# A change to a kernel

A Trainium2 kernel in raw Bass. Each change is traced through the code before it is run; then its result is given, and at the end why.

## The inputs

The reference program's inputs, by name, type and shape:

~~~text
x: float32 [64, 128, 64]
adj: float32 [64, 128, 128]
L0_gnn_W1: float32 [150, 64]
L0_gnn_b1: float32 [64]
L0_gnn_W2: float32 [64, 64]
L0_gnn_b2: float32 [64]
L1_gnn_weight: float32 [4, 1, 64, 64]
L1_gnn_bias: float32 [1, 1, 64]
~~~

## The kernel

This version passes the check below.

~~~python
import numpy as np
import concourse.bass as bass
from concourse import mybir
from contextlib import ExitStack
B, N, F = 64, 128, 64
NRBF = 150
LOG2 = float(np.log(2.0))
EPS = 1e-5
TILES = N // 2
OCT = 8
OCTETS = TILES // OCT
CAPS = [56, 38, 34, 30, 28, 26, 24, 24, 24, 22, 22, 22, 20, 20, 20, 18,
        20, 18, 18, 18, 18, 18, 16, 16, 18, 18, 16, 16, 16, 16, 16, 16,
        16, 16, 16, 14, 14, 14, 14, 14, 14, 14, 14, 14, 14, 14, 14, 14,
        14, 14, 14, 14, 14, 14, 14, 12, 14, 14, 14, 14, 14, 14, 14, 12]
GROUPS = B // 8
SLOTMAX = 64
ORDER = [3, 2, 4, 5, 6, 7, 1, 0]
LEVELS = []
ITEMS = 0
for o in ORDER:
    caps = CAPS[OCT * o:OCT * o + OCT]
    for lev in range(caps[0] // 2):
        live = sum(c > 2 * lev for c in caps)
        LEVELS.append((o, lev, live, ITEMS))
        ITEMS += live
UB = 8
BI = UB * OCT
NBLK = -(-ITEMS // BI)
assert ITEMS == NBLK * BI
UNITS = NBLK * UB
UC = OCT * 128
SORT_AHEAD = 16
PARTS = 6
PROWS = UB * 2 * PARTS
ONES = 96
KROWS = ONES + 3
KCH = 3
DMAX = 3.0
ZMAX = 40.0
PMAX = 2.0 ** 60
GBLK = N // (2 * UB)
GSTEPS = UB
LTB = 16
GR = 8
OCTET_END = {o: max(at + live for p, _, live, at in LEVELS if p == o) for o in ORDER}
DZ_ALL = 8 + 3 + OCTETS
def runs_of_unit(q):
    out = []
    for o, lev, live, at in LEVELS:
        a, b = max(at, OCT * q), min(at + live, OCT * q + OCT)
        if a < b:
            out.append((a - OCT * q, b - a, OCT * o + a - at, lev == 0, o))
    return out
def build(nc, x, adj, W1, b1, W2, b2, WL, biasL, c_e, c_f, out):
    f32, bf16, i32 = mybir.dt.float32, mybir.dt.bfloat16, mybir.dt.int32
    ALU = mybir.AluOpType
    ACT = mybir.ActivationFunctionType
    AX = mybir.AxisListType
    ctx = ExitStack()
    with ctx:
        def sb(name, shape, dt=f32):
            return ctx.enter_context(nc.sbuf_tensor(name, shape, dt))
        def pb(name, shape, dt=f32):
            return ctx.enter_context(nc.psum_tensor(name, shape, dt))
        def sem(name):
            return ctx.enter_context(nc.semaphore(name))
        V = sb("V", [128, TILES, N])
        LT = sb("LT", [128, B, N])
        PR = sb("PR", [128, TILES, 128])
        X = sb("X", [128, B, F])
        SRT = sb("SRT", [128, TILES, SLOTMAX])
        D = sb("D", [128, NBLK * BI, 2])
        BUF = sb("BUF", [128, 2, OCT, UB * 2 * PARTS], bf16)
        PT = sb("PT", [128, 2, UC], bf16)
        r1 = sb("r1", [128, BI, 2])
        dd = sb("dd", [128, BI, 2])
        dl = sb("dl", [128, BI, 2])
        e = sb("e", [128, 2, UC])
        t = sb("t", [128, UC])
        h = sb("h", [128, 2, UC])
        y = sb("y", [128, 2, UC])
        junk = sb("junk", [128, UC])
        ce = sb("ce", [128, KCH * UB * 128], mybir.dt.uint16)
        cf = sb("cf", [128, 1 + 128 + 64 + 128])
        identb = sb("identb", [128, 128], bf16)
        ident2 = sb("ident2", [128, 128])
        w1bd = sb("w1bd", [128, KCH, 128])
        w2bd = sb("w2bd", [128, 128])
        w1abs = sb("w1abs", [128, 128])
        b1c = sb("b1c", [128, 1])
        b2c = sb("b2c", [128, 1])
        b2p = sb("b2p", [128, 1])
        wl = sb("wl", [128, 4, 2 * F])
        biasr = sb("biasr", [128, F])
        cols = sb("cols", [128, 8])
        diag = sb("diag", [64, 64])
        C1 = sb("C1", [128, F])
        deg = sb("deg", [128, B])
        dinv = sb("dinv", [128, B])
        dinv2 = sb("dinv2", [128, B])
        enz = sb("enz", [128, B])
        mhalf = sb("mhalf", [128, B])
        stage = sb("stage", [128, 2, 4, 128])
        ie = sb("ie", [128, 4, 128])
        zc = sb("zc", [128, 8])
        okc = sb("okc", [128, OCTETS])
        okz = sb("okz", [128, 10])
        flagc = sb("flagc", [128, 8])
        flag = sb("flag", [1, 1], i32)
        onec = sb("onec", [128, 1])
        nl2 = sb("nl2", [128, 1])
        def small(buf, k, n=1):
            piece = buf[:, 512 * k:512 * (k + n)]
            return piece.rearrange("p (n b c) -> p n b c", n=n, b=GR) if n > 1 else \
                piece.rearrange("p (b c) -> p b c", b=GR)
        ef, hf, yf = (w[:, :, :].rearrange("p k m -> p (k m)") for w in (e, h, y))
        x1s = small(hf, 0, 2)
        x1t = hf[:, 1024:2048].rearrange("p (k b i) -> p k b i", k=2, b=GR // 2)
        b2s, xb = small(yf, 0, 2), small(yf, 2, 2)
        b3s = small(ef, 0, 2)
        xc1, xc2 = small(ef, 2), small(ef, 3)
        sq1, sq2 = small(t, 0), small(t, 1)
        v, b1s = small(junk, 0), small(junk, 1)
        v3 = PR[:, 0:4, :].rearrange("p k n -> p (k n)").rearrange("p (b c) -> p b c", b=GR)
        stf = stage[:, :, :, :].rearrange("p k g i -> p (k g i)")
        half, v2 = small(stf, 0), small(stf, 1)
        sm = sb("sm", [128, 2, GR])
        vs = sb("vs", [128, 2, GR])
        rs = sb("rs", [128, 2, GR])
        E = ce[:, :].bitcast(bf16).rearrange("p (c u m) -> p c u m", c=KCH, u=UB)
        kbias = cf[:, 0:1]
        ident = cf[:, 1:129]
        fold2 = cf[:, 129:193]
        ncap = cf[:, 193:321]
        e0, t0, h0, tq, phi0 = (cols[:, n:n + 1] for n in range(5))
        adj_o = adj.rearrange("b (o r i) j -> b o r i j", r=OCT, i=2)
        VG = PR[:, 0:OCT, :]
        LNP = V[:, :, :].rearrange("p a n -> p (a n)").rearrange("p (b i) -> p b i", b=B)
        Z0 = pb("Z0", [128, UC])
        Z1 = pb("Z1", [128, UC])
        Z2 = pb("Z2", [128, UC])
        PTPf = pb("PTPf", [128, 512])
        PTP = PTPf[:, :].bitcast(bf16)
        PM = pb("PM", [128, 512])
        QF = Z0[:, :].rearrange("p (b a c) -> p b a c", b=GR, a=2)
        QT = Z1[:, 0:512].rearrange("p (b i) -> p b i", b=GR // 2)
        Q3 = Z1[:, 512:1024].rearrange("p (b c) -> p b c", b=GR)
        Q2 = Z2[:, 0:512].rearrange("p (b c) -> p b c", b=GR)
        Q1 = Z2[:, 512:1024].rearrange("p (b c) -> p b c", b=GR)
        QO = PM[:, :].rearrange("p (b c) -> p b c", b=GR)
        names = """s_adjv s_adjn s_x s_cst s_w s_zero s_ones s_ident s_setA s_setP s_setD
                   s_arg s_e s_z1 s_t s_h s_z2 s_y s_p s_run s_mx s_mr s_sorted s_gath s_split
                   s_gp s_ptt s_pt s_deg s_d s_stage s_ltt s_ltev s_lt s_chk s_flp s_fl
                   s_lnp s_fold s_v s_ln s_x1 s_xt s_xte s_b3 s_b3e s_b2 s_b2e s_b1 s_b1e s_o s_fin s_out
                   s_rs s_gx s_ch s_gch s_hf s_u1 s_u1b s_xbp s_sq1 s_sq2 s_vs1 s_vs2 s_rs1 s_rs2 s_xc1 s_xc2 s_q3 s_b3c s_b2c s_wl2 s_l2 s_l1 s_l0 s_b2v s_b1v s_sf s_rdy s_wl s_dz g_load g_d g_split g_tr g_pt g_arg g_e g_z g_zb g_sp g_ab g_t g_l g_h g_acc g_ch g_parts s_parts g_done
                   s_vs s_b3h s_xb s_op""".split()
        S = {n: sem(n) for n in names}
        s_adjv = [sem(f"s_adjv{k}") for k in range(OCTETS)]
        s_adjn = [sem(f"s_adjn{k}") for k in range(8)]
        block = ctx.enter_context(nc.Block())
        @block.sync
        def _(sp):
            def rows(n):
                for i2 in range(2):
                    src = adj_o[:, ORDER[n], :, i2, :]
                    sp.dma_start(V[64 * i2:64 * i2 + 64, OCT * ORDER[n]:OCT * ORDER[n] + OCT, :], src)\
                        .then_inc(s_adjv[n], 16)
            rows(0)
            sp.dma_start(cf[:, :], c_f).then_inc(S["s_cst"], 16)
            sp.dma_start(ce[0:KROWS, 0:UB * 128], c_e[:, 0:UB * 128]).then_inc(S["s_cst"], 16)
            sp.wait_ge(S["s_zero"], 1)
            for a in range(2):
                sp.dma_start(w1bd[64 * a:64 * a + 64, 0, 64 * a:64 * a + 64], W1[0:64, :]).then_inc(S["s_w"], 16)
                sp.dma_start(w2bd[64 * a:64 * a + 64, 64 * a:64 * a + 64], W2).then_inc(S["s_w"], 16)
                sp.dma_start(b1c[64 * a:64 * a + 64, :], b1.rearrange("(f a) -> f a", a=1)).then_inc(S["s_w"], 16)
                sp.dma_start(b2c[64 * a:64 * a + 64, :], b2.rearrange("(f a) -> f a", a=1)).then_inc(S["s_w"], 16)
            for n in range(1, OCTETS):
                rows(n)
            for g in range(8):
                sp.dma_start(LT[:, 8 * g:8 * g + 8, :], adj[8 * g:8 * g + 8, :, :].rearrange("b i j -> i b j"))\
                    .then_inc(s_adjn[g], 16)
            sp.dma_start(X[:, :, :], x.rearrange("b i c -> i b c")).then_inc(S["s_x"], 16)
            for a in range(2):
                sp.dma_start(wl[64 * a:64 * a + 64, :, 64 * a:64 * a + 64], WL.rearrange("k a c o -> (a c) k o"))\
                    .then_inc(S["s_wl"], 16)
                for c in range(1, KCH):
                    k = min(64, NRBF - 64 * c)
                    sp.dma_start(w1bd[64 * a:64 * a + k, c, 64 * a:64 * a + 64], W1[64 * c:64 * c + k, :])\
                        .then_inc(S["s_wl"], 16)
            sp.dma_start(biasr[:, :], biasL.rearrange("a b o -> (a b) o").broadcast_to([128, F]))\
                .then_inc(S["s_wl"], 16)
            sp.dma_start(ce[0:KROWS, UB * 128:], c_e[:, UB * 128:]).then_inc(S["s_wl"], 16)
            sp.wait_ge(S["s_fl"], 1)
            general = sp.value_load(flag[0:1, 0:1])
            with sp.If(general != 0):
                with sp.Fori(0, OCTETS) as o:
                    sp.wait_ge(S["g_acc"], GSTEPS * GBLK * o + 1)
                    for i2 in range(2):
                        sp.dma_start(VG[64 * i2:64 * i2 + 64, :, :], adj_o[:, o, :, i2, :])\
                            .then_inc(S["g_load"], 16)
            for g in range(8):
                sp.wait_ge(S["s_fin"], g + 1)
                sp.dma_start(out[8 * g:8 * g + 8, :, :].rearrange("b i c -> i b c"), X[:, 8 * g:8 * g + 8, :])\
                    .then_inc(S["s_out"], 16)
            sp.wait_ge(S["s_out"], 8 * 16)
        @block.scalar
        def _(act):
            act.preload_act_table_set("natural_log_exp_and_others")
            act.wait_ge(S["s_cst"], 32)
            act.wait_ge(S["s_w"], 8 * 16)
            nc.scalar.activation(e0, kbias, ACT.Exp).then_inc(S["s_setA"], 1)
            act.wait_ge(S["s_setP"], 3)
            nc.scalar.activation(t0, PM[:, 2:3], ACT.Exp, bias=b1c[:, :]).then_inc(S["s_setA"], 1)
            act.wait_ge(S["s_setA"], 2)
            nc.scalar.activation(h0, t0, ACT.Ln, bias=1.0).then_inc(S["s_setA"], 1)
            act.wait_ge(S["s_setP"], 4)
            act.wait_ge(S["s_setD"], 3)
            nc.scalar.activation(tq, PM[:, 3:4], ACT.Exp, bias=b2p[:, :]).then_inc(S["s_setA"], 1)
            act.wait_ge(S["s_setA"], 4)
            nc.scalar.activation(phi0, tq, ACT.Ln, bias=1.0).then_inc(S["s_setA"], 1)
            def exp_rbf(q, k):
                act.wait_ge(S["s_arg"], q + 1)
                nc.scalar.activation(e[:, k, :], Z0[:, :], ACT.Exp).then_inc(S["s_e"], 1)
            def exp_z1(q, k):
                act.wait_ge(S["s_z1"], q + 1)
                act.wait_ge(S["s_h"], q) if not isinstance(q, int) or q else None
                nc.scalar.activation(t[:, :], Z1[:, :], ACT.Exp, bias=b1c[:, :]).then_inc(S["s_t"], 1)
            def ln_z1(q, k):
                act.wait_ge(S["s_t"], q + 1)
                nc.scalar.activation(h[:, k, :], t[:, :], ACT.Ln, bias=1.0).then_inc(S["s_h"], 1)
            def exp_z2(q, k, wait=True):
                act.wait_ge(S["s_z2"], q + 1)
                if wait:
                    act.wait_ge(S["s_p"], q - 1)
                nc.scalar.activation(y[:, k, :], Z2[:, :], ACT.Exp, bias=b2p[:, :]).then_inc(S["s_y"], 1)
            for q in range(4):
                exp_rbf(q, q % 2)
                if q >= 1:
                    exp_z1(q - 1, (q - 1) % 2)
                if q >= 3:
                    exp_z2(q - 3, (q - 3) % 2, wait=False)
                if q >= 1:
                    ln_z1(q - 1, (q - 1) % 2)
            exp_rbf(4, 0)
            exp_z1(3, 1)
            exp_z2(1, 1, wait=False)
            ln_z1(3, 1)
            exp_rbf(5, 1)
            exp_z1(4, 0)
            exp_z2(2, 0)
            ln_z1(4, 0)
            with act.Fori(3, UNITS // 2) as m:
                for k in range(2):
                    exp_rbf(2 * m + k, k)
                    exp_z1(2 * m + k - 1, 1 - k)
                    exp_z2(2 * m + k - 3, 1 - k)
                    ln_z1(2 * m + k - 1, 1 - k)
            exp_z1(UNITS - 1, 1)
            exp_z2(UNITS - 3, 1)
            ln_z1(UNITS - 1, 1)
            exp_z2(UNITS - 2, 0)
            exp_z2(UNITS - 1, 1)
            def logs(g):
                nc.scalar.activation(LNP[:, GR * g:GR * g + GR, :].rearrange("p b i -> p i b"),
                                     PR[:, :, :].rearrange("p t (i b) -> p (t i) b", i=2)[:, :, GR * g:GR * g + GR],
                                     ACT.Ln).then_inc(S["s_lnp"], 1)
            act.wait_ge(S["s_p"], UNITS)
            for g in range(8):
                logs(g)
            act.wait_ge(S["s_fl"], 1)
            general = act.value_load(flag[0:1, 0:1])
            with act.If(general != 0):
                with act.Fori(0, OCTETS * GBLK * GSTEPS) as m:
                    for c in range(KCH):
                        act.wait_ge(S["g_arg"], KCH * m + c + 1)
                        nc.scalar.activation(e[:, 0, :], Z0[:, :], ACT.Exp).then_inc(S["g_e"], 1)
                    for layer in range(2):
                        act.wait_ge(S["g_ab"], 2 * m + layer + 1)
                        nc.scalar.activation(t[:, :], y[:, 0, :], ACT.Exp, scale=-1.0).then_inc(S["g_t"], 1)
                        act.wait_ge(S["g_t"], 2 * m + layer + 1)
                        nc.scalar.activation(h[:, 1, :], t[:, :], ACT.Ln, bias=1.0).then_inc(S["g_l"], 1)
                act.wait_ge(S["g_done"], 1)
            act.wait_ge(S["s_fl"], 1)
            for g in range(-2, GROUPS + 2):
                k = g % 2
                if 0 <= g < GROUPS:
                    act.wait_ge(S["s_xt"], g + 1)
                    nc.scalar.activation(x1t[:, k, :, :], QT, ACT.Copy).then_inc(S["s_xte"], 1)
                if g + 2 < GROUPS:
                    act.wait_ge(S["s_fold"], g + 3)
                    if g + 2 >= 1:
                        act.wait_ge(S["s_u1"], g + 2)
                    nc.scalar.activation(half, QF[:, :, 0, :], ACT.Copy).then_inc(S["s_hf"], 1)
                if 0 <= g < GROUPS:
                    act.wait_ge(S["s_q3"], g + 1)
                    if g >= 2:
                        act.wait_ge(S["s_b1v"], g - 1)
                    nc.scalar.activation(b3s[:, k, :, :], Q3, ACT.Copy).then_inc(S["s_b3c"], 1)
                if g + 2 < GROUPS:
                    act.wait_ge(S["s_xc1"], g + 3)
                    if g + 2 >= 1:
                        act.wait_ge(S["s_vs1"], g + 2)
                    nc.scalar.activation(sq1, xc1, ACT.Square).then_inc(S["s_sq1"], 1)
                if 0 <= g < GROUPS:
                    act.wait_ge(S["s_l2"], g + 1)
                    if g >= 2:
                        act.wait_ge(S["s_xb"], g - 1)
                    nc.scalar.activation(b2s[:, k, :, :], Q2, ACT.Copy).then_inc(S["s_b2c"], 1)
                if 0 <= g - 1 < GROUPS:
                    act.wait_ge(S["s_xc2"], g)
                    if g - 1 >= 1:
                        act.wait_ge(S["s_vs2"], g - 1)
                    nc.scalar.activation(sq2, xc2, ACT.Square).then_inc(S["s_sq2"], 1)
        @block.tensor
        def _(pe):
            def mm(o, w, r, start=True, stop=True):
                return nc.tensor.matmul(o, w, r, start=start, stop=stop)
            def setup():
                pe.wait_ge(S["s_w"], 8 * 16)
                pe.wait_ge(S["s_setD"], 2)
                mm(PM[:, 0:1], w2bd[:, :], nl2[:, :]).then_inc(S["s_setP"], 1)
                mm(PM[:, 1:2], w1abs[:, :], onec[:, :]).then_inc(S["s_setP"], 1)
                pe.wait_ge(S["s_setA"], 1)
                pe.wait_ge(S["s_setD"], 4)
                mm(PM[:, 2:3], w1bd[:, 0, :], e0).then_inc(S["s_setP"], 1)
                pe.wait_ge(S["s_setA"], 3)
                mm(PM[:, 3:4], w2bd[:, :], h0).then_inc(S["s_setP"], 1)
                pe.wait_ge(S["s_setD"], 5)
                mm(PM[:, 64:128], ncap[0:64, :], diag[:, :]).then_inc(S["s_setP"], 1)
            def args(q, u, k, first=False):
                if not first:
                    pe.wait_ge(S["s_e"], q)
                for c in range(2):
                    last = mm(Z0[:, 512 * c:512 * c + 512], E[0:KROWS, 0, u, :],
                              PT[0:KROWS, k, 512 * c:512 * c + 512])
                last.then_inc(S["s_arg"], 1)
            def layer1(q, u):
                pe.wait_ge(S["s_e"], q + 1)
                pe.wait_ge(S["s_t"], q)
                for c in range(2):
                    last = mm(Z1[:, 512 * c:512 * c + 512], w1bd[:, 0, :], e[:, u % 2, 512 * c:512 * c + 512])
                last.then_inc(S["s_z1"], 1)
            def layer2(q, u):
                pe.wait_ge(S["s_h"], q + 1)
                pe.wait_ge(S["s_y"], q)
                for c in range(2):
                    last = mm(Z2[:, 512 * c:512 * c + 512], w2bd[:, :], h[:, u % 2, 512 * c:512 * c + 512])
                last.then_inc(S["s_z2"], 1)
            def transpose_block(bk, k):
                pe.wait_ge(S["s_split"], bk + 1)
                for r in range(OCT):
                    last = nc.tensor.transpose(PTP[0:PROWS, 128 * r:128 * r + 128], BUF[:, k, r, :], identb[:, :])
                last.then_inc(S["s_ptt"], 1)
            def transpose_lap(n, k):
                pe.wait_ge(S["s_stage"], n + 1)
                pe.wait_ge(S["s_ltev"], n)
                for g in range(4):
                    last = nc.tensor.transpose(PM[:, 128 * g:128 * g + 128], stage[:, k, g, :], ident)
                last.then_inc(S["s_ltt"], 1)
            setup()
            pe.wait_ge(S["s_ident"], 2)
            pe.wait_ge(S["s_ones"], 1)
            transpose_block(0, 0)
            pe.wait_ge(S["s_pt"], 1)
            args(0, 0, 0, first=True)
            def block_body(bk, k, first=False, last=False, lap=True):
                for u in range(UB):
                    q = UB * bk + u
                    if lap and u in (3, 7):
                        transpose_lap(2 * (bk - 1) + (u == 7), int(u == 7))
                    if u == 4 and not last:
                        transpose_block(bk + 1, 1 - k)
                    if u < UB - 1:
                        args(q + 1, u + 1, k)
                    elif not last:
                        pe.wait_ge(S["s_pt"], bk + 2)
                        args(q + 1, 0, 1 - k)
                    layer1(q, u)
                    if not (first and u < 2):
                        layer2(q - 2, u)
            block_body(0, 0, first=True, lap=False)
            pe.wait_ge(S["s_setD"], 6)
            for bk in range(1, NBLK):
                block_body(bk, bk % 2, last=bk == NBLK - 1)
            layer2(UNITS - 2, 0)
            layer2(UNITS - 1, 1)
            pe.wait_ge(S["s_chk"], 1)
            mm(PM[0:1, 0:1], flagc[:, 7:8], onec[:, :]).then_inc(S["s_flp"], 1)
            pe.wait_ge(S["s_lnp"], GROUPS)
            pe.wait_ge(S["s_lt"], LTB)
            pe.wait_ge(S["s_wl2"], 1)
            pe.wait_ge(S["s_fl"], 1)
            general = pe.value_load(flag[0:1, 0:1])
            with pe.If(general != 0):
                with pe.Fori(0, OCTETS * GBLK) as n:
                    pe.wait_ge(S["g_split"], n + 1)
                    for r in range(OCT):
                        last = nc.tensor.transpose(PTP[0:PROWS, 128 * r:128 * r + 128], BUF[:, 0, r, :], identb[:, :])
                    last.then_inc(S["g_tr"], 1)
                    pe.wait_ge(S["g_pt"], n + 1)
                    for u in range(GSTEPS):
                        m = GSTEPS * n + u
                        pe.wait_ge(S["g_acc"], m + 1)
                        for c in range(KCH):
                            if c:
                                pe.wait_ge(S["g_e"], KCH * m + c)
                            for a in range(2):
                                last = mm(Z0[:, 512 * a:512 * a + 512], E[0:KROWS, c, u, :],
                                          PT[0:KROWS, 0, 512 * a:512 * a + 512])
                            last.then_inc(S["g_arg"], 1)
                            pe.wait_ge(S["g_e"], KCH * m + c + 1)
                            for a in range(2):
                                last = mm(Z1[:, 512 * a:512 * a + 512], w1bd[:, c, :], e[:, 0, 512 * a:512 * a + 512],
                                          start=c == 0, stop=c == KCH - 1)
                        last.then_inc(S["g_z"], 1)
                        pe.wait_ge(S["g_h"], m + 1)
                        for a in range(2):
                            last = mm(Z2[:, 512 * a:512 * a + 512], w2bd[:, :], h[:, 0, 512 * a:512 * a + 512])
                        last.then_inc(S["g_z"], 1)
                pe.wait_ge(S["g_done"], 1)
            def fold(g):
                if g >= 1:
                    pe.wait_ge(S["s_hf"], g)
                    pe.wait_ge(S["s_sf"], g)
                for b in range(GR):
                    last = nc.tensor.transpose(QF[:, b, :, :].rearrange("p a c -> p (a c)"), LNP[:, GR * g + b, :],
                                               ident)
                last.then_inc(S["s_fold"], 1)
            def term(o, g, w, what):
                for b in range(0, GR, 2):
                    last = mm(o[:, b:b + 2, :], x1t[:, g % 2, b // 2, :], wl[:, w, :], stop=what is None)
                    if what is not None:
                        mm(o[:, b, :], LT[:, GR * g + b, :], what[:, b, :], start=False, stop=False)
                        last = mm(o[:, b + 1, :], LT[:, GR * g + b + 1, :], what[:, b + 1, :], start=False)
                return last
            for g in range(-2, GROUPS + 1):
                k = g % 2
                if 0 <= g < GROUPS:
                    pe.wait_ge(S["s_x1"], g + 1)
                    for b in range(0, GR, 2):
                        last = nc.tensor.transpose(QT[:, b // 2, :],
                                                   x1s[:, k, b:b + 2, :].rearrange("p b c -> p (b c)"), ident)
                    last.then_inc(S["s_xt"], 1)
                if g + 2 < GROUPS:
                    fold(g + 2)
                if 0 <= g - 1 < GROUPS:
                    pe.wait_ge(S["s_b2c"], g)
                    term(Q1, g - 1, 1, b2s[:, 1 - k, :, :]).then_inc(S["s_l1"], 1)
                if 0 <= g < GROUPS:
                    pe.wait_ge(S["s_xte"], g + 1)
                    term(Q3, g, 3, None).then_inc(S["s_q3"], 1)
                if 0 <= g - 1 < GROUPS:
                    pe.wait_ge(S["s_b1v"], g)
                    if g - 1 >= 1:
                        pe.wait_ge(S["s_o"], g - 1)
                    term(QO, g - 1, 0, b1s).then_inc(S["s_l0"], 1)
                if 0 <= g < GROUPS:
                    pe.wait_ge(S["s_b3c"], g + 1)
                    term(Q2, g, 2, b3s[:, k, :, :]).then_inc(S["s_l2"], 1)
        @block.vector
        def _(dve):
            V_ = nc.vector
            chain = [0]
            def link(ins):
                chain[0] += 1
                ins.then_inc(S["s_ch"], 1)
                dve.wait_ge(S["s_ch"], chain[0])
            V_.memset(nl2[:, :], -LOG2)
            V_.memset(onec[:, :], 1.0).then_inc(S["s_setD"], 1)
            def sort(first):
                if first % OCT == 0:
                    dve.wait_ge(s_adjv[first // OCT], 32)
                pair = [OCT * ORDER[n // OCT] + n % OCT for n in (first, first + 1)]
                rounds = max(-(-CAPS[a] // 8) for a in pair)
                for k in range(rounds):
                    for a in pair:
                        last = V_.max(SRT[:, a, 8 * k:8 * k + 8], V[:, a, :])
                    if k < rounds - 1:
                        link(last)
                        for a in pair:
                            mr = V_.match_replace(V[:, a, :], SRT[:, a, 8 * k:8 * k + 8], V[:, a, :], 0.0)
                        link(mr)
                last.then_inc(S["s_sorted"], 1)
            for n in range(0, OCT, 2):
                sort(n)
            dve.wait_ge(S["s_cst"], 32)
            V_.tensor_copy(identb[:, :], ident).then_inc(S["s_ident"], 1)
            V_.tensor_scalar(ident2[:, :], ident, 2.0, None, ALU.mult).then_inc(S["s_ident"], 1)
            dve.wait_ge(S["s_w"], 8 * 16)
            V_.scalar_tensor_tensor(w1abs[:, :], w1bd[:, 0, :], -1.0, w1bd[:, 0, :], ALU.mult, ALU.max)\
                .then_inc(S["s_setD"], 1)
            V_.memset(PT[ONES:KROWS, :, :], 1.0).then_inc(S["s_ones"], 1)
            dve.wait_ge(S["s_setP"], 2)
            V_.tensor_tensor(b2p[:, :], PM[:, 0:1], b2c[:, :], ALU.add).then_inc(S["s_setD"], 1)
            link(V_.scalar_tensor_tensor(zc[:, 0:1], b1c[:, :], -1.0, b1c[:, :], ALU.mult, ALU.max))
            V_.tensor_tensor(zc[:, 1:2], PM[:, 1:2], zc[:, 0:1], ALU.add).then_inc(S["s_setD"], 1)
            dve.wait_ge(S["s_setA"], 5)
            V_.tensor_scalar(diag[:, :], ident[0:64, 0:64], phi0[0:64, :], None, ALU.mult).then_inc(S["s_setD"], 1)
            dve.wait_ge(S["s_setP"], 5)
            V_.tensor_scalar(C1[:, :], PM[:, 64:128], 1.0 - N * LOG2, None, ALU.add).then_inc(S["s_setD"], 1)
            def evac_block(bk):
                dve.wait_ge(S["s_ptt"], bk + 1)
                if bk >= 2:
                    dve.wait_ge(S["s_arg"], UB * (bk - 1))
                V_.tensor_copy(PT[0:PROWS, bk % 2, :], PTP[0:PROWS, :]).then_inc(S["s_pt"], 1)
            def evac_lap(n):
                dve.wait_ge(S["s_ltt"], n + 1)
                dve.wait_ge(S["s_d"], 1 + n // 8)
                V_.tensor_tensor(LT[:, 4 * n:4 * n + 4, :], PM[:, :].rearrange("p (g i) -> p g i", g=4),
                                 dinv[:, 4 * n:4 * n + 4].unsqueeze(2).broadcast_to([128, 4, 128]), ALU.mult)\
                    .then_inc(S["s_ltev"], 1)
            counts = [0]
            def after_count():
                if counts[0]:
                    dve.wait_ge(S["s_dz"], counts[0])
                counts[0] += 1
            def kept_checks():
                dve.wait_ge(S["s_gath"], 1)
                for n in range(2):
                    at = NBLK * BI // 2 * n
                    after_count()
                    V_.tensor_scalar(junk[:, 0:NBLK * BI],
                                     D[:, at:at + NBLK * BI // 2, :].rearrange("p f s -> p (f s)"),
                                     0.0, 0.0, ALU.is_equal, ALU.add, accum_out=okz[:, 8 + n:9 + n])\
                        .then_inc(S["s_dz"], 1)
                after_count()
                V_.tensor_reduce(flagc[:, 0:1], D[:, :, :], AX.XY, ALU.max).then_inc(S["s_dz"], 1)
            def products_check(o):
                after_count()
                V_.tensor_scalar(junk[:, :], PR[:, OCT * o:OCT * o + OCT, :].rearrange("p t m -> p (t m)"), PMAX,
                                 0.0, ALU.is_le, ALU.add, accum_out=okc[:, o:o + 1]).then_inc(S["s_dz"], 1)
            evac_block(0)
            for n in range(OCT, SORT_AHEAD, 2):
                sort(n)
            runs_done = 0
            for bk in range(NBLK):
                for u in range(UB):
                    q = UB * bk + u
                    if u == 2 and bk + 1 < NBLK:
                        evac_block(bk + 1)
                    if bk == 0:
                        dve.wait_ge(s_adjn[u], 16)
                        V_.tensor_reduce(deg[:, 8 * u:8 * u + 8], LT[:, 8 * u:8 * u + 8, :], AX.X, ALU.add)\
                            .then_inc(S["s_deg"], 1)
                    if bk == 1:
                        after_count()
                        V_.tensor_scalar(junk[:, :], LT[:, 8 * u:8 * u + 8, :].rearrange("p b j -> p (b j)"), 0.0,
                                         0.0, ALU.is_equal, ALU.add, accum_out=okz[:, u:u + 1]).then_inc(S["s_dz"], 1)
                    if bk >= 1 and u in (2, 6):
                        evac_lap(2 * (bk - 1) + (u == 6))
                    if q == UNITS - 8:
                        dve.wait_ge(S["s_wl"], 8 * 16)
                        V_.tensor_scalar(wl[:, 0, :], wl[:, 0, :], 2.0, None, ALU.mult).then_inc(S["s_wl2"], 1)
                    if q == UNITS - 6:
                        kept_checks()
                    if SORT_AHEAD + 2 * q < TILES:
                        sort(SORT_AHEAD + 2 * q)
                    dve.wait_ge(S["s_y"], q + 1)
                    pieces = runs_of_unit(q)
                    for n, (r, live, tile, fresh, o) in enumerate(pieces):
                        src = y[:, q % 2, 128 * r:128 * (r + live)].rearrange("p (t m) -> p t m", m=128)
                        dst = PR[:, tile:tile + live, :]
                        if runs_done:
                            dve.wait_ge(S["s_run"], runs_done)
                        if fresh:
                            ins = V_.tensor_scalar(dst, src, 1.0, None, ALU.add)
                        else:
                            ins = V_.scalar_tensor_tensor(dst, src, 1.0, dst, ALU.add, ALU.mult)
                        ins.then_inc(S["s_run"], 1)
                        runs_done += 1
                    dve.wait_ge(S["s_run"], runs_done)
                    V_.sem_inc(S["s_p"], 1)
                    for n, o in enumerate(ORDER):
                        if OCT * q < OCTET_END[o] <= OCT * q + OCT:
                            products_check(o)
            dve.wait_ge(S["s_dz"], DZ_ALL)
            V_.tensor_reduce(flagc[:, 1:2], okz[:, 0:8], AX.X, ALU.add)
            V_.tensor_reduce(flagc[:, 2:3], okz[:, 8:10], AX.X, ALU.add)
            link(V_.tensor_reduce(zc[:, 2:3], okc[:, :], AX.X, ALU.add))
            link(V_.tensor_tensor(flagc[:, 3:4], flagc[:, 2:3], flagc[:, 1:2], ALU.subtract))
            link(V_.tensor_tensor(flagc[:, 5:6], flagc[:, 3:4], zc[:, 2:3], ALU.subtract))
            link(V_.tensor_scalar(flagc[:, 4:5], flagc[:, 0:1], DMAX, None, ALU.is_le))
            link(V_.scalar_tensor_tensor(flagc[:, 6:7], zc[:, 1:2], ZMAX, flagc[:, 4:5], ALU.is_le, ALU.add))
            link(V_.tensor_tensor(flagc[:, 7:8], flagc[:, 5:6], flagc[:, 6:7], ALU.subtract))
            V_.tensor_scalar(flagc[:, 7:8], flagc[:, 7:8], float(2 + OCTETS * UC + B * N - 2 * NBLK * BI), None,
                             ALU.add).then_inc(S["s_chk"], 1)
            dve.wait_ge(S["s_flp"], 1)
            V_.tensor_copy(flag[:, :], PM[0:1, 0:1]).then_inc(S["s_fl"], 1)
            dve.wait_ge(S["s_fl"], 1)
            general = dve.value_load(flag[0:1, 0:1])
            with dve.If(general != 0):
                dve.wait_ge(S["s_lnp"], OCTETS)
                V_.memset(V[:, :, :], 0.0).then_inc(S["g_acc"], 1)
                with dve.Fori(0, OCTETS) as o:
                    with dve.Fori(0, GBLK) as c:
                        n = GBLK * o + c
                        dve.wait_ge(S["g_load"], 32 * o + 32)
                        rows = VG.rearrange("p r (c u s) -> p c u r s", c=GBLK, u=UB)
                        V_.tensor_copy(D[:, 0:BI, :].rearrange("p (u r) s -> p u r s", u=UB), rows[:, c])\
                            .then_inc(S["g_d"], 1)
                        dve.wait_ge(S["g_tr"], n + 1)
                        V_.tensor_copy(PT[0:PROWS, 0, :], PTP[0:PROWS, :]).then_inc(S["g_pt"], 1)
                        with dve.Fori(0, GSTEPS) as u:
                            m = GSTEPS * n + u
                            for layer, (z, bias) in enumerate(((Z1, b1c), (Z2, b2p))):
                                dve.wait_ge(S["g_z"], 2 * m + layer + 1)
                                V_.tensor_scalar(junk[:, :], z[:, :], bias[:, :], None, ALU.add)\
                                    .then_inc(S["g_zb"], 1)
                                dve.wait_ge(S["g_zb"], 2 * m + layer + 1)
                                V_.scalar_tensor_tensor(y[:, 0, :], junk[:, :], -1.0, junk[:, :], ALU.mult, ALU.max)\
                                    .then_inc(S["g_ab"], 1)
                                dve.wait_ge(S["g_l"], 2 * m + layer + 1)
                                V_.scalar_tensor_tensor(h[:, 0, :], junk[:, :], 0.0, h[:, 1, :], ALU.max, ALU.add)\
                                    .then_inc(S["g_sp"], 1)
                                dve.wait_ge(S["g_sp"], 2 * m + layer + 1)
                                if layer == 0:
                                    dve.sem_inc(S["g_h"], 1)
                            sums = LNP.rearrange("p b (o i) -> p o i b", o=OCTETS)[:, o]
                            dve.wait_ge(S["g_acc"], m + 1)
                            V_.tensor_tensor(sums, sums, h[:, 0, :].rearrange("p (i b) -> p i b", b=B), ALU.add)\
                                .then_inc(S["g_acc"], 1)
                V_.memset(C1[:, :], 1.0 - N * LOG2).then_inc(S["g_done"], 1)
                dve.wait_ge(S["g_done"], 1)
            wide = [128, GR, F]
            def centre(src, dst, k):
                link(V_.tensor_reduce(sm[:, k, :], src, AX.X, ALU.add))
                return V_.scalar_tensor_tensor(dst, sm[:, k, :].unsqueeze(2).broadcast_to(wide), -1.0 / F, src,
                                               ALU.mult, ALU.add)
            def start1(g):
                dve.wait_ge(S["s_u1"], g + 1)
                if g >= 1:
                    dve.wait_ge(S["s_xc1"], g)
                V_.tensor_tensor(v, QF[:, :, 1, :], v2, ALU.add).then_inc(S["s_sf"], 1)
                dve.wait_ge(S["s_sf"], g + 1)
                link(V_.tensor_tensor(v, v, X[:, GR * g:GR * g + GR, :], ALU.mult))
                if g >= 1:
                    dve.wait_ge(S["s_x1"], g)
                centre(v, xc1, 0).then_inc(S["s_xc1"], 1)
            dve.wait_ge(S["s_x"], 16)
            for g in range(-2, GROUPS + 2):
                if 0 <= g + 1 < GROUPS:
                    dve.wait_ge(S["s_sq1"], g + 2)
                    V_.tensor_reduce(vs[:, 0, :], sq1, AX.X, ALU.add).then_inc(S["s_vs1"], 1)
                if 0 <= g - 2 < GROUPS:
                    dve.wait_ge(S["s_sq2"], g - 1)
                    V_.tensor_reduce(vs[:, 1, :], sq2, AX.X, ALU.add).then_inc(S["s_vs2"], 1)
                if 0 <= g - 1 < GROUPS:
                    dve.wait_ge(S["s_l1"], g)
                    V_.tensor_tensor(b1s, Q1, b3s[:, (g - 1) % 2, :, :], ALU.subtract).then_inc(S["s_b1v"], 1)
                if 0 <= g + 1 < GROUPS:
                    dve.wait_ge(S["s_rs1"], g + 2)
                    if g + 1 >= 2:
                        dve.wait_ge(S["s_xbp"], g)
                    V_.tensor_tensor(x1s[:, (g + 1) % 2, :, :], xc1, rs[:, 0, :].unsqueeze(2).broadcast_to(wide),
                                     ALU.mult).then_inc(S["s_x1"], 1)
                if g + 2 < GROUPS:
                    start1(g + 2)
                if 0 <= g - 2 < GROUPS:
                    dve.wait_ge(S["s_rs2"], g - 1)
                    V_.tensor_tensor(X[:, GR * (g - 2):GR * (g - 1), :], xc2,
                                     rs[:, 1, :].unsqueeze(2).broadcast_to(wide), ALU.mult).then_inc(S["s_fin"], 1)
                if 0 <= g - 1 < GROUPS:
                    dve.wait_ge(S["s_l0"], g)
                    dve.wait_ge(S["s_xb"], g)
                    if g - 1 >= 1:
                        dve.wait_ge(S["s_xc2"], g - 1)
                    V_.scalar_tensor_tensor(v3, QO, 0.5, xb[:, (g - 1) % 2, :, :], ALU.mult, ALU.add)\
                        .then_inc(S["s_o"], 1)
                    dve.wait_ge(S["s_o"], g)
                    if g - 1 >= 1:
                        dve.wait_ge(S["s_fin"], g - 1)
                    centre(v3, xc2, 1).then_inc(S["s_xc2"], 1)
        @block.gpsimd
        def _(pool):
            G = nc.gpsimd
            G.memset(w1bd[:, :, :], 0.0)
            G.memset(w2bd[:, :], 0.0)
            G.memset(wl[:, :, :], 0.0)
            G.memset(mhalf[:, :], -0.5).then_inc(S["s_zero"], 1)
            chain = [0]
            def link(ins):
                chain[0] += 1
                ins.then_inc(S["s_gch"], 1)
                pool.wait_ge(S["s_gch"], chain[0])
            def gather(bk):
                for o, lev, live, at in LEVELS:
                    if BI * bk <= at < BI * bk + BI:
                        pool.wait_ge(S["s_sorted"], OCT // 2 * (ORDER.index(o) + 1))
                        last = G.tensor_copy(D[:, at:at + live, :],
                                             SRT[:, OCT * o:OCT * o + live, 2 * lev:2 * lev + 2])
                return last
            def block_views(k, first):
                shape = "p (u r) s -> p u r s"
                return (BUF[:, k, :, :].rearrange("p r (u a s) -> p a u r s", u=UB, a=PARTS),
                        D[:, first:first + BI, :].rearrange(shape, u=UB), dd[:, :, :].rearrange(shape, u=UB),
                        r1[:, :, :].rearrange(shape, u=UB), dl[:, :, :].rearrange(shape, u=UB))
            def first_parts(part, dist, square, rest, rest2):
                G.tensor_tensor(square, dist, dist, ALU.mult)
                G.tensor_copy(part[:, 0], dist)
                return G.tensor_tensor(part[:, 3], dist, dist, ALU.mult)
            def second_parts(part, dist, square, rest, rest2):
                G.tensor_tensor(rest, dist, part[:, 0], ALU.subtract)
                G.tensor_tensor(part[:, 1], dist, part[:, 0], ALU.subtract)
                G.tensor_tensor(rest2, square, part[:, 3], ALU.subtract)
                return G.tensor_tensor(part[:, 4], square, part[:, 3], ALU.subtract)
            def third_parts(part, dist, square, rest, rest2):
                G.tensor_tensor(part[:, 2], rest, part[:, 1], ALU.subtract)
                return G.tensor_tensor(part[:, 5], rest2, part[:, 4], ALU.subtract)
            def split(bk):
                if bk >= 2:
                    pool.wait_ge(S["s_ptt"], bk - 1)
                if bk:
                    pool.wait_ge(S["s_split"], bk)
                views = block_views(bk % 2, BI * bk)
                first_parts(*views).then_inc(S["s_parts"], 1)
                pool.wait_ge(S["s_parts"], 2 * bk + 1)
                second_parts(*views).then_inc(S["s_parts"], 1)
                pool.wait_ge(S["s_parts"], 2 * bk + 2)
                third_parts(*views).then_inc(S["s_split"], 1)
            def scale_rows(n):
                if n >= 2:
                    pool.wait_ge(S["s_ltt"], n - 1)
                G.tensor_tensor(stage[:, n % 2, :, :], LT[:, 4 * n:4 * n + 4, :],
                                dinv2[:, 4 * n:4 * n + 4].unsqueeze(2).broadcast_to([128, 4, 128]), ALU.mult)\
                    .then_inc(S["s_stage"], 1)
            def add_diagonal(n):
                if n:
                    pool.wait_ge(S["s_lt"], n)
                link(G.tensor_tensor(ie[:, :, :], ident2[:, :].unsqueeze(1).broadcast_to([128, 4, 128]),
                                     enz[:, 4 * n:4 * n + 4].unsqueeze(2).broadcast_to([128, 4, 128]), ALU.mult))
                pool.wait_ge(S["s_ltev"], n + 1)
                G.tensor_tensor(LT[:, 4 * n:4 * n + 4, :], LT[:, 4 * n:4 * n + 4, :], ie[:, :, :], ALU.add)\
                    .then_inc(S["s_lt"], 1)
            def degree_roots(n):
                pool.wait_ge(S["s_deg"], 4 * n + 4)
                c = slice(32 * n, 32 * n + 32)
                G.tensor_scalar(enz[:, c], deg[:, c], 0.0, None, ALU.is_equal)
                G.tensor_scalar(dinv2[:, c], deg[:, c], 0.0, None, ALU.is_gt)
                link(G.tensor_scalar(dinv[:, c], deg[:, c], 1.2e-38, None, ALU.max))
                link(G.tensor_tensor(dinv[:, c], dinv[:, c], mhalf[:, c], ALU.pow))
                link(G.tensor_scalar(enz[:, c], enz[:, c], -1.0, 1.0, ALU.mult, ALU.add))
                link(G.tensor_tensor(dinv[:, c], dinv[:, c], dinv2[:, c], ALU.mult))
                G.tensor_scalar(dinv2[:, c], dinv[:, c], -2.0, None, ALU.mult).then_inc(S["s_d"], 1)
                pool.wait_ge(S["s_d"], n + 1)
            link(gather(0))
            split(0)
            link(gather(1))
            split(1)
            pool.wait_ge(S["s_ident"], 2)
            degree_roots(0)
            link(gather(2))
            split(2)
            scale_rows(0)
            scale_rows(1)
            degree_roots(1)
            for bk in range(2, NBLK + 2):
                if bk + 1 < NBLK:
                    link(gather(bk + 1))
                    if bk + 1 == NBLK - 1:
                        G.sem_inc(S["s_gath"], 1)
                    split(bk + 1)
                if bk < NBLK:
                    scale_rows(2 * bk - 2)
                    scale_rows(2 * bk - 1)
                if 2 * bk - 3 < LTB:
                    add_diagonal(2 * bk - 4)
                    add_diagonal(2 * bk - 3)
            pool.wait_ge(S["s_fl"], 1)
            general = pool.value_load(flag[0:1, 0:1])
            with pool.If(general != 0):
                with pool.Fori(0, OCTETS * GBLK) as n:
                    pool.wait_ge(S["g_d"], n + 1)
                    views = block_views(0, 0)
                    first_parts(*views).then_inc(S["g_parts"], 1)
                    pool.wait_ge(S["g_parts"], 2 * n + 1)
                    second_parts(*views).then_inc(S["g_parts"], 1)
                    pool.wait_ge(S["g_parts"], 2 * n + 2)
                    third_parts(*views).then_inc(S["g_split"], 1)
                pool.wait_ge(S["g_done"], 1)
            def root(n, k, ready, done):
                pool.wait_ge(ready, n)
                link(G.tensor_scalar(rs[:, k, :], vs[:, k, :], 1.0 / F, EPS, ALU.mult, ALU.add))
                G.tensor_tensor(rs[:, k, :], rs[:, k, :], mhalf[:, 0:GR], ALU.pow).then_inc(done, 1)
            def half_sums(g):
                pool.wait_ge(S["s_hf"], g + 1)
                if g >= 1:
                    pool.wait_ge(S["s_sf"], g)
                G.tensor_tensor(v2, half, C1[:, :].unsqueeze(1).broadcast_to([128, GR, F]), ALU.add)\
                    .then_inc(S["s_u1"], 1)
            for g in range(-2, GROUPS + 2):
                k = g % 2
                if 0 <= g + 1 < GROUPS:
                    root(g + 2, 0, S["s_vs1"], S["s_rs1"])
                if g + 2 < GROUPS:
                    half_sums(g + 2)
                if 0 <= g - 1 < GROUPS:
                    pool.wait_ge(S["s_b2c"], g)
                    pool.wait_ge(S["s_xbp"], g)
                    G.tensor_tensor(xb[:, 1 - k, :, :], xb[:, 1 - k, :, :], b2s[:, 1 - k, :, :], ALU.subtract)\
                        .then_inc(S["s_xb"], 1)
                if 0 <= g - 2 < GROUPS:
                    root(g - 1, 1, S["s_vs2"], S["s_rs2"])
                if 0 <= g < GROUPS:
                    pool.wait_ge(S["s_x1"], g + 1)
                    if g >= 2:
                        pool.wait_ge(S["s_o"], g - 1)
                    G.tensor_tensor(xb[:, k, :, :], x1s[:, k, :, :],
                                    biasr[:, :].unsqueeze(1).broadcast_to([128, GR, F]), ALU.add)\
                        .then_inc(S["s_xbp"], 1)
def _bf16_bits(a):
    b = np.ascontiguousarray(a, np.float32).view(np.uint32).astype(np.uint64)
    return ((b + 0x7fff + ((b >> 16) & 1)) >> 16).astype(np.uint16)
def _constants():
    ce = np.zeros((KROWS, KCH, UB, 2, 64), np.float32)
    k = np.arange(64 * KCH).reshape(KCH, 64)
    for u in range(UB):
        for s in range(2):
            for a in range(PARTS):
                ce[(u * PARTS + a) * 2 + s, :, u, s, :] = 2 * k if a < 3 else -10.0
    rest = np.broadcast_to((-0.1 * k.astype(np.float64) ** 2)[:, None, None, :], (KCH, UB, 2, 64))
    bits = _bf16_bits(ce)
    for n in range(3):
        bits[ONES + n] = _bf16_bits(rest)
        rest = rest - (bits[ONES + n].astype(np.uint32) << 16).view(np.float32)
    cf = np.zeros((128, 1 + 128 + 64 + 128), np.float32)
    cf[:, 0] = -0.1 * (np.arange(128) % 64).astype(np.float64) ** 2
    cf[:, 1:129] = np.eye(128)
    cf[:, 129:193] = np.concatenate([np.eye(64), np.eye(64)])
    cf[:, 193:321] = N - np.repeat(np.array(CAPS), 2)
    return bits.reshape(KROWS, -1), cf
def kernel(x, adj, L0_gnn_W1, L0_gnn_b1, L0_gnn_W2, L0_gnn_b2, L1_gnn_weight, L1_gnn_bias):
    import concourse.bacc as bacc
    from concourse.bass_utils import run_bass_kernel_spmd
    nc = bacc.Bacc("TRN2", target_bir_lowering=False, num_devices=1)
    c_e, c_f = _constants()
    arrays, args = {}, []
    for name, a in (("x", x), ("adj", adj), ("W1", L0_gnn_W1), ("b1", L0_gnn_b1), ("W2", L0_gnn_W2),
                    ("b2", L0_gnn_b2), ("WL", L1_gnn_weight), ("biasL", L1_gnn_bias), ("c_e", c_e), ("c_f", c_f)):
        a = np.ascontiguousarray(a)
        arrays[f"in_{name}"] = a
        args.append(nc.dram_tensor(f"in_{name}", a.shape, mybir.dt.from_np(a.dtype), kind="ExternalInput").ap())
    out = nc.dram_tensor("out_y", (B, N, F), mybir.dt.float32, kind="ExternalOutput").ap()
    build(nc, *args, out)
    r = run_bass_kernel_spmd(nc, [arrays], core_ids=[0])
    return r.results[0]["out_y"]
~~~

## The check

Each version is built for the chip and then run in the instruction-level simulator with its race detector on. The run must end, and the outputs must be finite and agree with the reference within bounds. A version can fail by a data race, a semaphore race, a deadlock, NaN or inf, wrong values, a read of memory that it has not written, or a refusal by the build. The simulator fills memory that was never written with NaN and refuses most reads of bytes that still belong to an earlier tile. The race detector takes semaphore waits and drains, with what follows from them, as order. Queue order serves between TensorE's matmuls and transposes, except in the row-tile case below; on another engine it does not order a compute instruction's write after an earlier compute instruction's read, whatever the distance. It also counts as data races, when nothing orders them, two engines on one PSUM bank and 32-partition quadrant, reads included; two matmuls from different row tiles of one tiling mode into one bank and quadrant; and two Pool instructions in which different Q7 cores both read or both write the same 16 partitions, the cores being counted from each operand's start partition. A wait on an engine's compute instruction covers its earlier compute instructions. Most reads of SBUF or PSUM bytes last written under another tensor's name are refused, padding included.

## Change 1, to the kernel above

~~~diff
--- before.py
+++ after.py
@@ -15,7 +15,7 @@
         14, 14, 14, 14, 14, 14, 14, 12, 14, 14, 14, 14, 14, 14, 14, 12]
 GROUPS = B // 8
 SLOTMAX = 64
-ORDER = [3, 2, 4, 5, 6, 7, 1, 0]
+ORDER = [4, 3, 5, 6, 7, 2, 1, 0]
 LEVELS = []
 ITEMS = 0
 for o in ORDER:
~~~

### Trace

1. The diff has one hunk. `ORDER` goes from `[3, 2, 4, 5, 6, 7, 1, 0]` to `[4, 3, 5, 6, 7, 2, 1, 0]`. It touches the `LEVELS` offsets, `ITEMS`, `OCTET_END`, `runs_of_unit`, the order of the `rows(n)` DMAs into V, the order of `sort`, and the `s_sorted` value awaited in `gather`. No shape in SBUF or PSUM is named in it.

2. Does `assert ITEMS == NBLK * BI` still hold? The items of an octet are half the sum of its caps: o0 130, o1 84, o2 71, o3 66, o4 59, o5 56, o6 55, o7 55. The sum is 576 = 9 * 64 in any order. NBLK stays 9 and UNITS stays 72, so the assert and the size of D are unchanged.

3. Do the loads and sorts name the same tiles? `rows(n)` writes octet `ORDER[n]` of V and increments `s_adjv[n]`, twice by 16. `sort(first)` waits `s_adjv[first // OCT]` for 32 and takes `OCT * ORDER[n // OCT] + n % OCT`. For first = 0 that is tiles 32 and 33 with n = 0, the octet loaded by `rows(0)`. The pair's caps are 16 and 16, so there are 2 rounds, filling SRT columns 0..15. Levels 0..7 read columns up to 15. This place is consistent.

4. Where do the level boundaries fall? Old order: octet 3 has caps 18, 18 and six of 16. Levels 0..7 hold 8 items each, at 0, 8, ..., 56, and level 8 starts at 64. Octet 2 starts at 66. So every level with `at` below 64 belonged to octet 3.
New order: octet 4 has caps 16, 16, 16 and five of 14. Levels 0..6 hold 8 each, at 0..48, and level 7 has 3 live at 56. Octet 3 therefore starts at 59, and its level 0 has at = 59 and live = 8, covering 59..66.

5. What does `gather(0)` now wait for? The test `BI * bk <= at < BI * bk + BI` with bk = 0 accepts at = 59. For that level the Pool queue executes `pool.wait_ge(S["s_sorted"], OCT // 2 * (ORDER.index(o) + 1))`. With ORDER.index(3) = 1 the value is 8. The octet 4 levels needed only 4, and before the change 4 was the largest value needed by this gather.

6. Can `s_sorted` reach 8 in time? Each `sort` call increments it once. The Vector queue first runs `for n in range(0, OCT, 2): sort(n)`, four calls, giving 4. The setup steps follow. Then comes `evac_block(0)`, and only after it `for n in range(OCT, SORT_AHEAD, 2): sort(n)`, which gives 5 to 8.
`evac_block(0)` begins with `dve.wait_ge(S["s_ptt"], bk + 1)`, so it needs `s_ptt` at 1.

7. Who raises `s_ptt`? `transpose_block(0, 0)` on TensorE does, after `pe.wait_ge(S["s_split"], bk + 1)`, that is 1. `s_split` reaches 1 only by `third_parts` in `split(0)`, which stands after `link(gather(0))` on the Pool queue. Another source of `s_split`, `s_ptt` or `s_sorted` would break the loop; no other increments of them are printed.
The cycle is: Pool waits for `s_sorted` 8, Vector holds at 4 waiting for `s_ptt` 1, and TensorE waits for `s_split` 1 from Pool. Each queue executes its waits in program order, so none can step past.

8. Can the setup before the cycle fail otherwise? Pool's memsets raise `s_zero` before `gather(0)`, so the weight DMAs go out and `s_w` reaches 128. `s_setD` goes 1, 2, 4 and on to 6, with `s_setP` reaching 5 and `s_setA` 5; none of these waits for a gather. The setup completes as before the change.
The octet 4 copies in `gather(0)` read SRT after `s_sorted` 4, so they are ordered behind the sorts.

9. The later places are briefly seen. `runs_of_unit` and `OCTET_END` are computed from the same `LEVELS`, so the products agree with D. Later gathers would meet other sort counts, but execution never reaches them.

10. The finding of step 7 depends on no timing and holds on every schedule. No race or bad read is found ahead of it. The forecast is a deadlock at the first block: Pool in `gather(0)`, Vector in `evac_block(0)`, TensorE in `transpose_block(0, 0)`.

Verdict before the run: it deadlocks (chance of passing: 2 in 100).

### Result

The version deadlocked.

~~~text
DeadlockException: Deadlock detected!
simulate(): machine quiescent with 58 timeline(s) still parked — deadlock:
  core 0 I-158: parked on SemWait { wait: SyncWait { sync_type: semaphore, id: 111, ant_name: Some("s_arg"), wait_mode: sem_ge_imm, wait_value: Some(1), wait_reg: None }, receive_overhead_ns: 8 }
  core 0 I-2242: parked on SemWait { wait: SyncWait { sync_type: semaphore, id: 126, ant_name: Some("s_ptt"), wait_mode: sem_ge_imm, wait_value: Some(1), wait_reg: None }, receive_overhead_ns: 7 }
[cut]
~~~

## Trying a fix

Steps 5 to 7 found it: the printed `s_ptt` park at 1 is `evac_block(0)`; `s_arg` at 1 follows. Eight sorts must precede it. Likewise `gather(1)` includes octet 5 at 125 and needs 12, but only 10 precede `evac_block(1)`; `SORT_AHEAD` 20 supplies 12.

~~~diff
--- before.py
+++ after.py
@@ -31,5 +31,5 @@
 UNITS = NBLK * UB
 UC = OCT * 128
-SORT_AHEAD = 16
+SORT_AHEAD = 20
 PARTS = 6
 PROWS = UB * 2 * PARTS
@@ -531,7 +531,7 @@
                 V_.tensor_scalar(junk[:, :], PR[:, OCT * o:OCT * o + OCT, :].rearrange("p t m -> p (t m)"), PMAX,
                                  0.0, ALU.is_le, ALU.add, accum_out=okc[:, o:o + 1]).then_inc(S["s_dz"], 1)
-            evac_block(0)
             for n in range(OCT, SORT_AHEAD, 2):
                 sort(n)
+            evac_block(0)
             runs_done = 0
             for bk in range(NBLK):
~~~

Ten sorts now precede `evac_block(0)`, and units 0 and 1 add two before `evac_block(1)`. Later gathers need 16, 20, 24, 28 and 32; the sorts before their evacuations give at least 20, 28 and then 32. The in-loop sorts total 22, so all 32 run once, and octet waits still fall on multiples of 8. The early sorts need only unconditional loads. The remaining risk is an ordering hidden by the first deadlock. Chance of passing: 93 in 100.

The patched version passed the check.

The run confirms that both edits together pass with the new `ORDER` kept; it was not run on a chip. The moved `evac_block(0)` with `SORT_AHEAD` left at 16 was not run, so the need for 12 in `gather(1)` rests on the count in the code. The patch cures the cycle. Six more sorts now stand ahead of `evac_block(0)`. The wait for 8 in `gather(0)` needs four of them there; the other two need only precede `evac_block(1)`. Cutting levels at block ends in `gather` would not be a cure by itself: items 59 to 63 of block 0 belong to octet 3, so block 0 would still need sorts beyond the first four.

## Why change 1 failed

The deciding rule comes from the code: each queue meets its waits in program order, so a count that a block's gather awaits has to be reached before the Vector queue waits for that same block.

Before the change octet 3 came first with 66 items. Every level starting in block 0 was its own, and four sorts were enough.

The cycle depends on no timing, and the Trainium skill's "Debugging Trainium Hangs" page names an unsatisfiable set of semaphore waits as a cause of hangs, so a chip would hang too (not run).

The trace in hindsight. The forecast of the trace was right, and steps 4 to 7 decided it. The message names no engine, and `split(2)` on Pool would wait for the same `s_ptt` value as `evac_block(0)`, so the code decides between them. Step 9 left the later gathers at a brief look. A recount there gives a need for 12 sorts in `gather(1)` against 10 made before `evac_block(1)`, a second cycle that the first would hide. No run showed it alone, and the patched version supplies the count for both.

To carry over. When a reorder changes where each group starts, recompute which groups start inside each block, the first and the later ones, and compare the semaphore value its gather then needs with the increments made before the producer's first wait on that block.
